# A change to a kernel

A Trainium2 kernel in Tile for eight cores. Each change is traced through the code before it is run; then its result is given, and at the end why.

## The inputs

From the reference program:

~~~python
kernel_name = 'mk_sandwich_d2_jaxref_r8_d471f6'
~~~

The reference program's inputs, by name, type and shape, before any split over the cores:

~~~text
L0_attn_x: bfloat16 [2, 1024, 128]
L0_attn_Wq: bfloat16 [128, 128]
L0_attn_Wk: bfloat16 [128, 128]
L0_attn_Wv: bfloat16 [128, 128]
L0_attn_Wproj: bfloat16 [128, 128]
L0_attn_bproj: bfloat16 [128]
L0_attn_Wpre: bfloat16 [128, 128]
L0_attn_bpre: bfloat16 [128]
L0_attn_pi: bfloat16 [1]
L0_ffn_router_weight: bfloat16 [8, 128]
L0_ffn_ff_pre_act_weight: bfloat16 [8, 512, 128]
L0_ffn_gate_weight: bfloat16 [8, 512, 128]
L0_ffn_ff_post_act_weight: bfloat16 [8, 128, 512]
L1_attn_Wq: bfloat16 [128, 128]
L1_attn_Wk: bfloat16 [32, 128]
L1_attn_Wv: bfloat16 [32, 128]
L1_attn_Wo: bfloat16 [128, 128]
L1_attn_E: bfloat16 [255, 8]
L1_ffn_fc1_A: bfloat16 [32, 128, 64]
L1_ffn_fc1_B: bfloat16 [32, 64, 512]
L1_ffn_fc2_A: bfloat16 [32, 512, 64]
L1_ffn_fc2_B: bfloat16 [32, 64, 128]
L1_ffn_fc1_logits: bfloat16 [32]
L1_ffn_fc2_logits: bfloat16 [32]
~~~

## The kernel

This version passes the check below. Parts that the changes do not touch are left out, as marked.

~~~python
import numpy as np
import ml_dtypes
from concourse import mybir
import concourse.bass as bass
AF = mybir.ActivationFunctionType
OP = mybir.AluOpType
AX = mybir.AxisListType
f32 = mybir.dt.float32
bf = mybir.dt.bfloat16
ALL = ("core_a", "core_b", "hbm")
GROUPS = [list(range(8))]
RS8 = float(1.0 / np.sqrt(8.0))
def input_shard_spec():
    return {
        "L0_attn_x": ("core_a", ("core_b", "hbm"), None),
        "L0_ffn_ff_pre_act_weight": (ALL, None, None),
        "L0_ffn_gate_weight": (ALL, None, None),
        "L0_ffn_ff_post_act_weight": (ALL, None, None),
        "L1_ffn_fc1_B": (None, None, ALL),
        "L1_ffn_fc2_A": (None, ALL, None),
    }
def _consts():
    p = np.arange(128)
    cb = np.zeros((128, 148), np.float32)
    cb[:, :128] = np.eye(128)
    cb[:, 128:144] = (p[:, None] // 8) == np.arange(16)[None]
    cb[:, 144:148] = (p[:, None] // 8) % 4 == np.arange(4)[None]
    ce = np.zeros((128, 1024), np.float32)
    v = np.arange(512)
    j = 254 - np.clip(v - 128, 0, 254)
    for half in range(2):
        ce[:, 512 * half:512 * (half + 1)] = (p[:, None] + 128 * half) == j[None]
    pc = np.zeros((8, 128, 8), np.float32)
    for r in range(8):
        qb = r % 4
# ... lines 36 to 40 left out
        for rr in range(1, 4):
            pc[r, :, 4 + rr] = qb + rr >= 4
    return cb.astype(ml_dtypes.bfloat16), ce.astype(ml_dtypes.bfloat16), pc
def kernel(tc, ins, outs):
    nc = tc.nc
# ... lines 46 to 49 left out
    pc_d = nc.inline_tensor(pcn, name="cst_core")
    idf_d = nc.inline_tensor(np.eye(128, dtype=np.float32), name="cst_idf")
    io_d = nc.inline_tensor(np.arange(512, dtype=np.float32)[None], name="cst_iota")
    pid = nc.partition_id()
    qb = pid % 4
    bat = pid // 4
    slots = [None] + [bat * 4 + (qb + rr) % 4 for rr in range(1, 4)]
    with tc.sbuf_pool(name="sb", bufs=1) as sb, tc.psum_pool(name="ps", bufs=1) as ps, \
            tc.tile_pool(name="dr", bufs=1, space=bass.MemoryType.DRAM) as dr:
        def mm(dt=f32):
            n = 512 if dt == f32 else 1024
            return ps.tile([128, n], dt, name="mm", tag="mm", bufs=3)
        def big(dt=f32):
            n = 1024 if dt == f32 else 2048
            return ps.tile([128, n], dt, name="S", tag="S", bufs=2)
        def ob():
            return ps.tile([128, 512], f32, name="O", tag="O", bufs=1)
        def tmp(shape, dt, name, bufs=2):
            return sb.tile(shape, dt, name=name, tag=name, bufs=bufs)
        def gather(dst, src):
            with tc.collective(replica_groups=GROUPS, shared_outs=[dst], sems=1) as cc:
                (recv,) = cc.sems
                inc = cc.remote_dma_broadcast_einops(dst, src, remote_sem=recv, repeat="R p f -> S p R f")
                cc.wait_inc(recv, inc, acquire=[dst])
        X = sb.tile([128, 2, 128], bf, name="X")
        x = ins["L0_attn_x"]
        nc.sync.dma_start(out=X[:], in_=x[0].rearrange("(n p) c -> p n c", p=128))
        cb = sb.tile([128, 148], bf, name="cb")
# ... lines 78 to 82 left out
        for k, e in (("Wq", nc.sync), ("Wk", nc.scalar), ("Wpre", nc.sync), ("Wv", nc.scalar)):
            W0[k] = sb.tile([128, 128], bf, name="W0" + k)
            e.dma_start(out=W0[k][:], in_=ins["L0_attn_" + k][:, :])
        bpre_r = sb.tile([1, 128], bf, name="bpre_r")
        nc.sync.dma_start(out=bpre_r[:], in_=ins["L0_attn_bpre"][:].unsqueeze(0))
        pib = sb.tile([128, 1], bf, name="pib")
        nc.sync.dma_start(out=pib[:], in_=ins["L0_attn_pi"][:].partition_broadcast(128))
        EW = sb.tile([128, 3, 4, 128], bf, name="EW")
        for i, k in enumerate(("ff_pre_act_weight", "gate_weight")):
            nc.sync.dma_start(out=EW[:, i], in_=ins["L0_ffn_" + k][0].rearrange("(n p) c -> p n c", p=128))
        nc.sync.dma_start(out=EW[:, 2], in_=ins["L0_ffn_ff_post_act_weight"][0].rearrange("h (n c) -> h n c", n=4))
        W0["Wproj"] = sb.tile([128, 128], bf, name="W0Wproj")
        nc.sync.dma_start(out=W0["Wproj"][:], in_=ins["L0_attn_Wproj"][:, :])
        rw_s = sb.tile([8, 128], bf, name="rw_s")
        nc.sync.dma_start(out=rw_s[:], in_=ins["L0_ffn_router_weight"][:, :])
        pc = sb.tile([128, 8], f32, name="pc")
        nc.sync.dma_start(out=pc[:], in_=pc_d[bass.ds(pid, 1)].rearrange("a p c -> p (a c)"))
        brow = sb.tile([128, 128], bf, name="brow")
        idf = sb.tile([128, 128], f32, name="idf")
        L1w = {k: sb.tile([rows, 128], bf, name="L1" + k) for k, rows in (("Wq", 128), ("Wk", 32), ("Wv", 32), ("Wo", 128))}
        Es = sb.tile([128, 2, 8], bf, name="Es")
        ce = sb.tile([128, 1024], bf, name="ce")
        A1 = sb.tile([128, 32, 64], bf, name="A1")
        B1 = sb.tile([128, 16, 64], bf, name="B1")
        A2 = sb.tile([64, 32, 64], bf, name="A2")
        B2 = sb.tile([128, 16, 128], bf, name="B2")
        lg = sb.tile([128, 2, 32], bf, name="lg")
        def touch(dsts, src):
            for d in dsts:
                nc.gpsimd.tensor_copy(d, src)
        def loads_b(src):
            touch([brow[0:1, 0:1], idf[0:1, 0:1], ce[0:1, 0:1]] + [L1w[k][0:1, 0:1] for k in L1w] + [lg[0:1, 0, 0:1], lg[0:1, 1, 0:1]], src)
            nc.sync.dma_start(out=brow[:], in_=ins["L0_attn_bproj"][:].partition_broadcast(128))
            nc.sync.dma_start(out=idf[:], in_=idf_d[:, :])
            for i in (1, 2):
                nc.sync.dma_start(out=lg[:, i - 1], in_=ins["L1_ffn_fc%d_logits" % i][:].partition_broadcast(128))
            for k in L1w:
                nc.sync.dma_start(out=L1w[k][:], in_=ins["L1_attn_" + k][:, :])
            nc.gpsimd.memset(Es[:], 0.0)
            nc.sync.dma_start(out=Es[:, 0], in_=ins["L1_attn_E"][0:128, :])
            nc.sync.dma_start(out=Es[0:127, 1], in_=ins["L1_attn_E"][128:255, :])
            nc.sync.dma_start(out=ce[:], in_=ce_d[:, :])
        def loads_c(src):
            touch([A1[0:1, 0, 0:1], B1[0:1, 0, 0:1], A2[0:1, 0, 0:1], B2[0:1, 0, 0:1]], src)
            nc.sync.dma_start(out=A1[:], in_=ins["L1_ffn_fc1_A"].rearrange("p i r -> i p r"))
            nc.sync.dma_start(out=B1[:], in_=ins["L1_ffn_fc1_B"].rearrange("(n a) r f -> (a r) n f", a=2))
            nc.sync.dma_start(out=A2[:], in_=ins["L1_ffn_fc2_A"].rearrange("p f r -> f p r"))
            nc.sync.dma_start(out=B2[:], in_=ins["L1_ffn_fc2_B"].rearrange("(n a) r f -> (a r) n f", a=2))
        nhalf = sb.tile([128, 2], f32, name="nhalf")
        nc.gpsimd.memset(nhalf[:], -0.5)
        warm = sb.tile([128, 512], bf, name="warm")
        nc.vector.memset(warm[:], 0.0)
        ones = sb.tile([1, 512], bf, name="ones")
        nc.gpsimd.memset(ones[:], 1.0)
        def rstd(var, n):
            ve = tmp([128, n], f32, "ve%d" % n, 3)
            nc.vector.tensor_scalar(ve[:], var, 1e-5, None, OP.add)
            rs = tmp([128, n], f32, "rs%d" % n, 3)
            nc.gpsimd.tensor_tensor(rs[:], ve[:], nhalf[:, 0:n], OP.pow)
            return rs
        def ln_stats(src):
            st = tmp([128, 6], f32, "st", 3)
            nc.vector.bn_stats(st[:], src)
            mv = tmp([128, 2], f32, "mv", 3)
            nc.vector.bn_aggr(mv[:], st[:])
            return mv[:, 0:1], rstd(mv[:, 1:2], 1)[:]
        def layernorm(dst, src):
            m, r = ln_stats(src)
            nc.vector.tensor_scalar(dst, src, m, r, OP.subtract, OP.mult)
        def ln_res_ln(y, res, x_new, x_ln):
            m, r = ln_stats(y)
            z = tmp([128, 128], f32, "z_res", 3)
            nc.vector.scalar_tensor_tensor(z[:], y, r, res, OP.mult, OP.add)
            layernorm(x_ln, z[:])
            mr = tmp([128, 1], f32, "mr", 3)
            nc.gpsimd.tensor_tensor(mr[:], m, r, OP.mult)
            nc.gpsimd.tensor_scalar(x_new, z[:], mr[:], None, OP.subtract)
        def adv(g, n=1):
            for _ in range(n):
                next(g, None)
        def drain(*gens):
            gens = list(gens)
            while gens:
                for g in list(gens):
                    try:
                        next(g)
                    except StopIteration:
                        gens.remove(g)
        def gseq(*gens):
            for g in gens:
                yield from g
        ET = mybir.EngineType
        ms = tc.manual_schedule(engines={ET.PE, ET.DVE, ET.Pool})
        ms.__enter__()
        def heat(dst, n):
            for _ in range(n):
                nc.tensor.matmul(dst, warm[:, 0:128], warm[:, 0:dst.shape[-1]], start=True, stop=True)
        wp = ob()
        heat(wp[:], 12)
        st = sb.tile([128, 2, 6], f32, name="st2")
        mv = sb.tile([128, 2, 2], f32, name="mv2")
        for t in range(2):
            nc.vector.bn_stats(st[:, t], X[:, t])
        for t in range(2):
            nc.vector.bn_aggr(mv[:, t], st[:, t])
        rs2 = rstd(mv[:, :, 1], 2)
        mskf = sb.tile([128, 4], f32, name="mskf")
        nc.vector.tensor_copy(mskf[:], msk4)
        xn = sb.tile([128, 2, 128], bf, name="xn")
        for t in range(2):
            nc.vector.tensor_scalar(xn[:, t], X[:, t], mv[:, t, 0:1], rs2[:, t:t + 1], OP.subtract, OP.mult)
        xnT = sb.tile([128, 4, 256], bf, name="xnT")
        p = mm(bf)
        for t in range(2):
            nc.tensor.transpose(p[:, t * 128:(t + 1) * 128], xn[:, t], ident)
        heat(wp[:], 1)
        nc.vector.tensor_copy(xnT[:, 0], p[:, 0:256])
        xnA = sb.tile([128, 8, 256], bf, name="xnA")
        gather(xnA[:], xnT[:, 0])
        Va = sb.tile([128, 8, 16, 9], bf, name="Va0")
        nc.gpsimd.memset(Va[:, 0:2], 1.0)
        nc.gpsimd.memset(Va[:, 2:8], 1.0)
        pis = sb.tile([128, 1], f32, name="pis")
        kT = sb.tile([128, 4, 256], bf, name="kT0")
        preT = sb.tile([128, 4, 256], bf, name="preT")
        EL = sb.tile([128, 8, 256], bf, name="EL")
        qz = sb.tile([128, 4, 256], bf, name="qz0")
        qT = sb.tile([128, 256], bf, name="qT0")
        preqs = sb.tile([128, 256], bf, name="preqs")
        xno = sb.tile([128, 2, 128], f32, name="xno")
        resid = sb.tile([128, 2, 128], f32, name="resid")
        def qzb(qt):
            for h in range(4):
                nc.vector.tensor_scalar(qz[:, h, qt * 128:(qt + 1) * 128], qT[:, qt * 128:(qt + 1) * 128], mskf[:, h:h + 1], None, OP.mult)
        def pre_mm(p, r):
            nc.tensor.matmul(p, bpre_r[:], ones[:, 0:256], start=True, stop=False)
            nc.tensor.matmul(p, W0["Wpre"][:], xnT[:, r], start=False, stop=True)
        def pre_act(p):
            th = tmp([128, 256], f32, "th", 2)
            nc.scalar.activation(th[:], p, AF.Tanh, scale=0.5)
            return th
        def pre_dve(p, th, r):
            nc.vector.scalar_tensor_tensor(preT[:, r], th[:], 1.0, p, OP.add, OP.mult)
        def v_mm(p, r):
            for t in range(2):
                nc.tensor.matmul(p[:, t * 128:(t + 1) * 128], xnT[:, r, t * 128:t * 128 + 128], W0["Wv"][:], start=True, stop=True)
        def v_dve(p, r):
            nc.vector.tensor_copy(Va[:, 2 * r:2 * r + 2, :, 0:8].rearrange("p n h d -> p (n h) d"), p[:, 0:256].rearrange("p (n d) -> p n d", d=8))
        def el_mm(p, r):
            for t in range(2):
                nc.tensor.matmul(p[:, t * 256:(t + 1) * 256], preT[:, r, t * 128:(t + 1) * 128], preT[:, 0], start=True, stop=True)
        def el_act(p, r):
            nc.scalar.activation(EL[:, 2 * r:2 * r + 2], p[:].rearrange("p (n q) -> p n q", n=2), AF.Exp, scale=pis[:])
        def rgen(r):
            p = mm()
            nc.tensor.matmul(p[:, 0:256], W0["Wk"][:], xnT[:, r], start=True, stop=True)
            pre_mm(p[:, 256:512], r)
            yield
            nc.vector.tensor_copy(kT[:, r], p[:, 0:256])
            th = pre_act(p[:, 256:512])
            yield
            pre_dve(p[:, 256:512], th, r)
            yield
            pv = mm()
            v_mm(pv, r)
            yield
            v_dve(pv, r)
            pe = mm()
            el_mm(pe, r)
            yield
            el_act(pe, r)
            yield
        pa = mm()
        nc.tensor.matmul(pa[:, 0:256], W0["Wq"][:], xnT[:, 0], start=True, stop=True)
        nc.tensor.matmul(pa[:, 256:512], W0["Wk"][:], xnT[:, 0], start=True, stop=True)
        nc.vector.tensor_scalar(qT[:], pa[:, 0:256], RS8, None, OP.mult)
        nc.scalar.copy(kT[:, 0], pa[:, 256:512])
        pb_ = mm()
        pre_mm(pb_[:, 0:256], 0)
        v_mm(pb_[:, 256:512], 0)
        th0 = pre_act(pb_[:, 0:256])
        WTo = sb.tile([128, 3, 4, 128], bf, name="WTo")
        gmp = {}
        def gm_t(i):
            gmp[i] = mm(bf)
            for c in range(4):
                nc.tensor.transpose(gmp[i][:, c * 128:(c + 1) * 128], EW[:, i, c], ident)
        def gm_e(i, act):
            src = gmp[i][:, 0:512].rearrange("p (n c) -> p n c", n=4)
            if act:
                nc.scalar.copy(WTo[:, i], src)
            else:
                nc.vector.tensor_copy(WTo[:, i], src)
        gm_t(0)
        gm_e(0, True)
        qzb(0)
        WA = sb.tile([128, 8, 1536], bf, name="WA")
        rwT = sb.tile([128, 8], f32, name="rwT")
        def g_router_w():
            p = mm(bf)
            nc.tensor.transpose(p[:, 0:8], rw_s[:], ident[0:8, 0:8])
            yield
            nc.vector.tensor_copy(rwT[:], p[:, 0:8])
        W1 = sb.tile([128, 4, 128], bf, name="W1")
        W2 = sb.tile([128, 4, 128], bf, name="W2")
        wse = []
        def g_l1ffn_lg():
            for i in range(2):
                mx = sb.tile([128, 1], f32, name="lmx%d" % i)
                nc.vector.reduce_max(mx[:], lg[:, i], AX.X)
                nmx = sb.tile([128, 1], f32, name="lnm%d" % i)
                nc.gpsimd.tensor_scalar(nmx[:], mx[:], -1.0, None, OP.mult)
                yield
                ex = sb.tile([128, 32], f32, name="lex%d" % i)
                sm = sb.tile([128, 1], f32, name="lsm%d" % i)
                nc.scalar.activation(ex[:], lg[:, i], AF.Exp, bias=nmx[:], accum_out=sm[:])
                yield
                rc = sb.tile([128, 1], f32, name="lrc%d" % i)
                nc.vector.reciprocal(rc[:], sm[:])
                w = sb.tile([128, 16], f32, name="lw%d" % i)
# ... lines 303 to 308 left out
        W12 = sb.tile([128, 8, 128], bf, name="W12")
        A1T = sb.tile([128, 16, 128], bf, name="A1T")
        A2T = sb.tile([128, 16, 64], bf, name="A2T")
        def g_l1ffn_w():
            for qr in range(2):
# ... lines 314 to 319 left out
                for j in range(8):
                    blk = qr * 8 + j
                    nc.scalar.activation(A1T[:, blk], p[:, j * 128:(j + 1) * 128], AF.Copy, scale=wse[0][:, blk:blk + 1])
                    if j % 2 == 1:
                        yield
# ... lines 325 to 329 left out
            for blk in range(16):
                nc.scalar.activation(A2T[:, blk], p[:, blk * 64:(blk + 1) * 64], AF.Copy, scale=wse[1][:, blk:blk + 1])
                if blk % 4 == 3:
                    yield
            W12o = sb.tile([128, 128], bf, name="W12o")
# ... lines 335 to 348 left out
        def g_l1ffn_w2():
            nc.gpsimd.tensor_copy(W1[:].rearrange("p j (a f) -> p (j a) f", a=2), W12[:, :, 0:64])
            W2t = sb.tile([128, 4, 128], bf, name="W2t")
            nc.gpsimd.tensor_copy(W2t[:].rearrange("p j (a f) -> p (j a) f", a=2), W12[:, :, 64:128])
            yield
            yield
            yield
            p = mm(bf)
            for j in range(4):
                nc.tensor.transpose(p[:, j * 128:(j + 1) * 128], W2t[:, j], ident)
            yield
            nc.vector.tensor_copy(W2[:], p[:, 0:512].rearrange("p (n c) -> p n c", n=4))
        WT1 = {"Wk": sb.tile([128, 4, 32], bf, name="L1Tk"), "Wqp": sb.tile([128, 4, 4, 8], bf, name="L1Tqp"),
               "Wqr": sb.tile([128, 16, 16, 8], bf, name="L1Tqr"), "Wv": sb.tile([128, 32], bf, name="L1Tv"),
               "Wo": sb.tile([128, 128], bf, name="L1To")}
        T = sb.tile([128, 496], bf, name="T")
        Tm = sb.tile([128, 240], bf, name="Tm")
        Tp = sb.tile([128, 240], bf, name="Tp")
        efar = sb.tile([128, 4], f32, name="efar")
        def g_l1attn_T():
            p = mm()
            for half in range(2):
                nc.tensor.matmul(p[0:8, :], Es[:, half], ce[:, 512 * half:512 * (half + 1)], start=half == 0, stop=half == 1)
            yield
            exs = sb.tile([8, 512], bf, name="exs")
            nc.vector.tensor_copy(exs[:], p[0:8, :])
            exd = dr.tile([8, 512], bf, name="exd")
            nc.sync.dma_start(out=exd[:], in_=exs[:])
            for i in range(16):
                nc.sync.dma_start(out=T[8 * i:8 * i + 8, :], in_=exd[:, 15 - i:15 - i + 496])
        def g_l1attn_E():
            ef = sb.tile([128, 4], f32, name="ef")
            nc.gpsimd.tensor_copy(ef[:, 0:1], T[:, 495:496])
            nc.gpsimd.tensor_copy(ef[:, 1:2], T[:, 0:1])
            t0 = sb.tile([128, 2], f32, name="t0")
            nc.gpsimd.tensor_tensor(t0[:, 0:1], ef[:, 0:1], pc[:, 0:1], OP.mult)
            nc.gpsimd.tensor_tensor(t0[:, 1:2], ef[:, 1:2], pc[:, 2:3], OP.mult)
            nc.gpsimd.tensor_scalar(Tm[:], T[:, 0:240], pc[:, 1:2], t0[:, 0:1], OP.mult, OP.add)
            nc.gpsimd.tensor_scalar(Tp[:], T[:, 256:496], pc[:, 3:4], t0[:, 1:2], OP.mult, OP.add)
            df = sb.tile([128, 1], f32, name="df")
            nc.gpsimd.tensor_tensor(df[:], ef[:, 1:2], ef[:, 0:1], OP.subtract)
            nc.gpsimd.tensor_scalar(efar[:], pc[:, 4:8], df[:], ef[:, 0:1], OP.mult, OP.add)
            yield
        def g_l1attn_w():
            for k, n in (("Wq", 128), ("Wk", 32), ("Wv", 32), ("Wo", 128)):
                p = mm(bf)
                nc.tensor.transpose(p[:, 0:n], L1w[k][:], ident[0:n, 0:n])
                yield
                if k == "Wk":
                    nc.vector.tensor_copy(WT1[k][:], p[:, 0:32].unsqueeze(1).to_broadcast([128, 4, 32]))
                elif k == "Wq":
                    t = sb.tile([128, 128], bf, name="L1Tq")
                    nc.vector.tensor_scalar(t[:], p[:, 0:n], RS8, None, OP.mult)
                    t2 = WT1["Wqp"]
                    nc.gpsimd.tensor_copy(t2[:], t[:].rearrange("p (g a d) -> p a g d", g=4, a=4))
                    for a in range(4):
                        nc.gpsimd.tensor_copy(WT1["Wqr"][:, 4 * a:4 * a + 4], t2[:, a].unsqueeze(2).to_broadcast([128, 4, 16, 8]))
                else:
                    nc.vector.tensor_copy(WT1[k][:], p[:, 0:n])
                yield
        def qk_mm(q):
            S = ps.tile([128, 2, 4, 128], f32, name="S", tag="S", bufs=2)
            qt, kt = q["qt"], q["kt"]
            nb = q["near"](qt, kt) if q["near"] else None
            for u, quad in enumerate(q["quads"]):
                rows = slice(32 * quad, 32 * quad + 32)
                nc.tensor.matmul(S[:, u], q["lhs"](qt, kt)[rows], q["qz"][rows, :, qt * 128:(qt + 1) * 128],
                                 start=True, stop=True)
            for u, quad in enumerate(q["quads"]):
                if nb is not None:
                    nb(S[:, u], quad)
                if q.get("sub") is not None:
                    nc.tensor.matmul(S[:, u], neg16[:], q["sub"][:, 4 * quad:4 * quad + 4], start=False, stop=True, skip_group_check=True)
                if q["EL"] == "pe":
                    nc.tensor.matmul(S[:, u], preT[:, kt // 2, (kt % 2) * 128:(kt % 2) * 128 + 128],
                                     preqs[:, qt * 128:(qt + 1) * 128].unsqueeze(1).to_broadcast([128, 4, 128]),
                                     start=False, stop=True, skip_group_check=True)
            return S
        def run_steps(steps, fa={}, fm={}, fb={}, late=0):
            n = len(steps)
            Ss, Ps, due = {}, {}, {}
            Oc = {}
            def qk(i):
                Ss[i] = qk_mm(steps[i])
            def av(i):
                q = steps[i]
                qt, kt = q["qt"], q["kt"]
                if q["first"]:
                    if qt in q["before"]:
                        q["before"][qt](Oc.get(qt - 1))
                    Oc[qt] = ob()[:, 0:144].rearrange("p (h d) -> p h d", d=9)
                P = Ps.pop(i)
                for u, quad in enumerate(q["quads"]):
                    for hq in range(4):
                        h = 4 * quad + hq
                        nc.tensor.matmul(Oc[qt][:, h], P[:, u, hq], q["v"](kt, h), start=q["first"] and u == 0 and hq == 0,
                                         stop=q["last"] and u == 1 and hq == 3, skip_group_check=True)
            nq = [0]
            Pq = {}
            def mul(i):
                q = steps[i]
                P = Pq.pop(i)
                P2 = tmp([128, 2, 4, 128], bf, "P2", 5)
                e = q["EL"][:, q["kt"], q["qt"] * 128:(q["qt"] + 1) * 128]
                (nc.gpsimd if q["pool"] else nc.vector).tensor_tensor(P2[:].rearrange("p u h q -> p (u h) q"), P[:].rearrange("p u h q -> p (u h) q"), e.unsqueeze(1).to_broadcast([128, 8, 128]), OP.mult)
                Ps[i] = P2
                due.setdefault(i + (4 if q["pool"] else 2), []).append(i)
            def upto(k):
                while nq[0] <= min(k, n - 1):
                    qk(nq[0])
                    nq[0] += 1
            upto(0 if late else 1)
            for i in range(n):
                for f in fa.get(i, ()):
                    f()
                q = steps[i]
                P = tmp([128, 2, 4, 128], bf, "P", 5)
                nc.scalar.activation(P[:], Ss.pop(i)[:], AF.Exp)
                for f in fm.get(i, ()):
                    f()
                upto(i + 1 if i < late else i + 2)
                if q["EL"] is not None and q["EL"] != "pe":
                    Pq[i] = P
                else:
                    Ps[i] = P
                    due.setdefault(i + 1, []).append(i)
                if i - 1 in Pq:
                    mul(i - 1)
                for j in sorted(due.pop(i, ())):
                    av(j)
                for f in fb.get(i, ()):
                    f()
            for k in sorted(Pq):
                mul(k)
            for k in sorted(due):
                for j in sorted(due[k]):
                    av(j)
            return Oc
        x1 = sb.tile([128, 2, 128], f32, name="x1")
        x1lT = sb.tile([128, 2, 128], bf, name="x1lT")
        gw = sb.tile([128, 2, 8], f32, name="gw")
        lrt = sb.tile([128, 2, 8], f32, name="lrt")
        t8t = sb.tile([128, 2, 8], f32, name="t8t")
        selt = sb.tile([128, 2, 8], f32, name="selt")
        okt = sb.tile([128, 2, 16], f32, name="okt")
        F = sb.tile([128, 16], bf, name="F")
        nc.gpsimd.memset(F[:], 0.0)
        onec = sb.tile([128, 1], bf, name="onec")
        nc.gpsimd.memset(onec[:], 1.0)
        neg16 = sb.tile([16, 128], bf, name="neg16")
        nc.gpsimd.memset(neg16[:], -1.0)
        flag = sb.tile([1, 1], mybir.dt.int32, name="flag")
        def l0_norm(O, qt=None):
            on = tmp([128, 16, 8], bf, "on")
            rec = tmp([128, 16], f32, "rec")
            nc.vector.reciprocal(rec[:], O[:, :, 8])
            if qt is not None:
                hi = tmp([128, 16], f32, "rechi")
                nc.gpsimd.tensor_scalar(okt[:, qt], rec[:], 1e-30, None, OP.is_ge)
                nc.gpsimd.tensor_scalar(hi[:], rec[:], 1e8, None, OP.is_le)
                nc.gpsimd.tensor_tensor(okt[:, qt], okt[:, qt], hi[:], OP.mult)
            nc.vector.tensor_tensor(on[:], O[:, :, 0:8], rec[:].unsqueeze(2).to_broadcast([128, 16, 8]), OP.mult)
            return on
        def g_ln_res_ln(y, res, x_new, x_ln):
            st = tmp([128, 6], f32, "st4", 4)
# ... lines 514 to 530 left out
        def g_l0_post(qt, on):
# ... lines 532 to 537 left out
            p = mm()
            nc.tensor.matmul(p[:, 0:128], onT[:], W0["Wproj"][:], start=True, stop=True)
            yield
            y = tmp([128, 128], f32, "y")
# ... lines 542 to 552 left out
            p = mm()
            nc.tensor.matmul(p[:, 0:8], xlT[:], rwT[:], start=True, stop=True)
            yield
            l = lrt[:, qt]
# ... lines 557 to 572 left out
        acc = sb.tile([128, 2, 128], f32, name="acc")
        def g_expert(qt, e):
# ... lines 575 to 577 left out
            else:
                P = big()
                pg, pp = P[:, 0:512], P[:, 512:1024]
            for c in range(4):
                nc.tensor.matmul(pg[:, c * 128:(c + 1) * 128], w[:, 1, c], x1lT[:, qt], start=True, stop=True)
            for c in range(4):
                nc.tensor.matmul(pp[:, c * 128:(c + 1) * 128], w[:, 0, c], x1lT[:, qt], start=True, stop=True)
            t = tmp([128, 512], f32, "tg", 3)
            h = tmp([128, 512], bf, "hg", 3)
            nc.scalar.activation(t[:], pg, AF.Silu)
            yield
            nc.vector.tensor_tensor(h[:], pp, t[:], OP.mult)
            yield
            pob = ob()
            po = pob[:, 0:128]
            for c in range(4):
                nc.tensor.matmul(po, h[:, c * 128:(c + 1) * 128], w[:, 2, c], start=c == 0, stop=c == 3)
            yield
            g = gw[:, qt, e:e + 1]
            if e == 0:
                nc.scalar.activation(acc[:, qt], po, AF.Copy, scale=g)
            else:
                t = tmp([128, 128], f32, "tacc", 3)
                nc.scalar.activation(t[:], po, AF.Copy, scale=g)
                nc.gpsimd.tensor_tensor(acc[:, qt], acc[:, qt], t[:], OP.add)
        def g_pipe(gens, lag):
            live = []
            gens = list(gens)
            k = 0
            while gens or live:
                if gens and k % lag == 0:
                    live.append(gens.pop(0))
                for g in list(live):
                    try:
                        next(g)
                    except StopIteration:
                        live.remove(g)
                k += 1
                yield
        ons = {}
        def mkstep0(i):
            qt, j = i // 16, i % 16
            kt, half = j // 2, j % 2
            return dict(qt=qt, kt=kt, quads=(2 * half, 2 * half + 1), near=None, qz=qz, EL="pe" if j in (3, 11) else EL,
                        lhs=lambda q_, kt: kT[:, kt // 2, (kt % 2) * 128:(kt % 2) * 128 + 128],
                        v=lambda kt, h: Va[:, kt, h], first=j == 0, last=j == 15,
                        before={1: lambda O: ons.__setitem__(0, l0_norm(O, 0))},
                        pool=i in (6, 9))
        def f_start():
            nc.vector.tensor_scalar(pis[:], pib[:], float(0.25 / np.sqrt(128.0)), None, OP.mult)
            pre_dve(pb_[:, 0:256], th0, 0)
            pe = mm()
            el_mm(pe, 0)
            el_act(pe, 0)
            nc.vector.tensor_scalar(preqs[:], preT[:, 0], pis[:], None, OP.mult)
            v_dve(pb_[:, 256:512], 0)
        rg = {r: rgen(r) for r in range(1, 4)}
        gT = g_l1attn_T()
        gE = g_l1attn_E()
        post0 = None
        def A(g, n=1):
            return lambda: adv(g, n)
        def f_resid():
            for t in range(2):
                nc.gpsimd.tensor_scalar(xno[:, t], X[:, t], mv[:, t, 0:1], rs2[:, t:t + 1], OP.subtract, OP.mult)
            nc.gpsimd.tensor_tensor(resid[:], xno[:], brow[:].unsqueeze(1).to_broadcast([128, 2, 128]), OP.add)
        hold = {}
        def f_post0():
            hold["p0"] = g_l0_post(0, ons[0])
        def P0(n):
            return lambda: adv(hold["p0"], n)
        c0 = gseq(rg[1], rg[2], rg[3], gT, g_router_w(), g_l1attn_w())
        from collections import defaultdict
        fa, fm, fb = defaultdict(list), defaultdict(list), defaultdict(list)
        fm[0] = [f_start]
        def f_copies():
            for r in range(1, 4):
                nc.vector.tensor_copy(xnT[:, r:r + 1], xnA[:, bass.ds(slots[r], 1)])
        fm[1].append(f_copies)
        for where, sl in ((fa, (3, 4, 6, 7, 9, 10)), (fb, (2, 3, 4, 5, 6, 7, 8, 9, 10)), (fm, (5, 8, 11))):
            for i in sl:
                where[i].append(A(c0))
        fb[0].append(lambda: gm_t(1))
        fb[1].append(lambda: (gm_e(1, False), gm_t(2)))
        fb[2].append(lambda: (gm_e(2, False), gather(WA[:], WTo[:].rearrange("p a n c -> p (a n c)"))))
        fb[5].append(lambda: loads_b(xnT[0:1, 1, 0:1]))
        fb[11].append(f_resid)
        fb[12].append(lambda: loads_c(WA[0:1, 0, 0:1]))
        fb[12].append(lambda: qzb(1))
        for i in range(12, 18):
            fa[i].append(A(c0))
            fb[i].append(A(c0))
        fb[18].append(lambda: (adv(c0, 20), f_post0()))
        for i in range(19, 31):
            fa[i].append(P0(1))
        gfl = g_l1ffn_lg()
        for i in range(19, 25):
            fb[i].append(A(gfl))
        fb[25].append(A(gE))
        exp0 = g_pipe([g_expert(0, e) for e in range(8)], 1)
        fb[31].append(lambda: (drain(hold["p0"]), adv(exp0)))
        Oc = run_steps([mkstep0(i) for i in range(32)], fa, fm, fb, late=3)
        on1 = l0_norm(Oc[1], 1)
        gf = g_l1ffn_w()
        post1 = g_l0_post(1, on1)
        for k in range(40):
            done = next(post1, "x") == "x"
            if next(exp0, "x") == "x":
                adv(gf)
                if done:
                    break
        x2 = sb.tile([128, 2, 128], f32, name="x2")
        x2l = sb.tile([128, 2, 128], bf, name="x2l")
        x2T = sb.tile([128, 2, 128], bf, name="x2T")
        KVr = sb.tile([128, 4, 328], bf, name="KVr")
        KV = KVr[:, 0]
        nc.gpsimd.memset(KV[:, 256:328], 1.0)
        qz1 = sb.tile([128, 4, 256], bf, name="qz1")
        qT1 = sb.tile([128, 256], bf, name="qT1")
        Qbd = sb.tile([128, 16, 256], bf, name="Qbd")
        def g_l1_in(qt):
# ... lines 699 to 705 left out
            p = mm()
            nc.tensor.matmul(p[:, 0:128], WT1["Wk"][:].rearrange("p a n -> p (a n)"), x2T[:, qt], start=True, stop=True)
            nc.tensor.matmul(p[:, 128:160], x2T[:, qt], WT1["Wv"][:], start=True, stop=True)
            yield
            nc.vector.tensor_copy(KV[:, qt * 128:qt * 128 + 128], p[:, 0:128])
            nc.vector.tensor_copy(KV[:, 256 + 36 * qt:292 + 36 * qt].rearrange("p (n d) -> p n d", d=9)[:, :, 0:8], p[:, 128:160].rearrange("p (n d) -> p n d", d=8))
        def g_l1_qz(qt, alloc):
            sl = slice(qt * 128, qt * 128 + 128)
            p = alloc()
            nc.tensor.matmul(p[:, 0:128], WT1["Wqp"][:].rearrange("p a g d -> p (a g d)"), x2T[:, qt], start=True, stop=True)
            yield
            nc.vector.tensor_copy(qT1[:, sl], p[:, 0:128])
            for half in range(2):
                for h in range(2 * half, 2 * half + 2):
                    nc.vector.tensor_scalar(qz1[:, h, sl], qT1[:, sl], mskf[:, h:h + 1], None, OP.mult)
                yield
        def g_l1_qbd(qt, alloc):
            sl = slice(qt * 128, qt * 128 + 128)
            for quad in range(4):
                p = alloc()
                for j in range(4):
                    nc.tensor.matmul(p[:, j * 128:(j + 1) * 128], WT1["Wqr"][:, 4 * quad + j].rearrange("p i d -> p (i d)"), x2T[:, qt], start=True, stop=True)
                yield
                nc.vector.tensor_tensor(Qbd[:, 4 * quad:4 * quad + 4, sl].rearrange("p h (g i) -> p h g i", i=16),
                                        p[:, 0:512].rearrange("p (h g i) -> p h g i", h=4, i=16),
                                        msk.unsqueeze(1).unsqueeze(1).to_broadcast([128, 4, 8, 16]), OP.mult)
        drain(g_pipe([g_expert(1, e) for e in range(8)], 1), gseq(g_l1_in(0), g_l1_qz(0, mm)))
        nc.scalar.activation(tmp([128, 1], f32, "dume")[:], nhalf[:, 0:1], AF.Exp)
        lb0 = g_l1_qbd(0, mm)
        for _ in g_l1_in(1):
# ... lines 736 to 738 left out
        KVa = sb.tile([128, 8, 328], bf, name="KVa")
        gather(KVa[:], KV)
        nearset = {0: {7: -1, 0: 0, 1: 1}, 1: {0: 0, 1: 1, 2: 2}}
        def near1(qt, kt):
            if kt not in nearset[qt]:
                return None
            r = nearset[qt][kt]
            def emit(Sk, quad):
                for gl in range(8):
                    gq = 8 * qt + gl
                    off = 128 * r - 16 * gq
                    if r == -1:
                        w = Tm[:, off + 240:off + 368]
                    elif r == 2:
                        w = Tp[:, off - 16:off + 112]
                    else:
                        w = T[:, off + 240:off + 368]
                    nc.tensor.matmul(Sk[:, :, gl * 16:(gl + 1) * 16], w, Qbd[:, 4 * quad:4 * quad + 4, gq * 16:(gq + 1) * 16],
                                     start=False, stop=True, skip_group_check=True)
            return emit
        kfar = sb.tile([128, 4, 256], bf, name="kfar")
        def lhs1(qt, kt):
            src = KVr if kt in nearset[qt] else kfar
            return src[:, kt // 2, (kt % 2) * 128:(kt % 2) * 128 + 128]
        def l1_norm(O):
            on = tmp([128, 4, 4, 8], bf, "on1")
            rec = tmp([128, 16], f32, "rec")
            nc.vector.reciprocal(rec[:], O[:, :, 8])
            nc.vector.tensor_tensor(on[:].rearrange("p g a d -> p a g d"), O[:, :, 0:8].rearrange("p (a g) d -> p a g d", a=4),
                                    rec[:].rearrange("p (a g) -> p a g", a=4).unsqueeze(3).to_broadcast([128, 4, 4, 8]), OP.mult)
            return on
        x3 = sb.tile([128, 2, 128], f32, name="x3")
        x3T = sb.tile([128, 2, 128], bf, name="x3T")
        def g_l1_post(qt, on, alloc):
            p = alloc(bf)
            nc.tensor.transpose(p[:, 0:128], on[:].rearrange("p g a d -> p (g a d)"), ident)
            yield
            onT = tmp([128, 128], bf, "onT")
            nc.vector.tensor_copy(onT[:], p[:, 0:128])
            yield
            p = alloc()
            nc.tensor.matmul(p[:, 0:128], onT[:], WT1["Wo"][:], start=True, stop=True)
            yield
            y = tmp([128, 128], f32, "y")
            nc.vector.tensor_copy(y[:], p[:, 0:128])
            xl = tmp([128, 128], bf, "xl3")
            yield from g_ln_res_ln(y[:], x2[:, qt], x3[:, qt], xl[:])
            yield
            p = alloc(bf)
            nc.tensor.transpose(p[:, 0:128], xl[:], ident)
            yield
            nc.vector.tensor_copy(x3T[:, qt], p[:, 0:128])
        seq = [[(k, f) for f in range(2) for k in (0, 1)] + [(k, f) for k in (2, 7, 3, 6, 4, 5) for f in range(2)],
               [(k, f) for k in (0, 3, 1, 4, 2, 5, 6, 7) for f in range(2)]]
        def mkstep1(i):
            qt, j = i // 16, i % 16
            kt, half = seq[qt][j]
            return dict(qt=qt, kt=kt, quads=(2 * half, 2 * half + 1), near=near1, qz=qz1, EL=None, lhs=lhs1,
                        v=lambda kt, h: KVr[:, kt // 2, 256 + 36 * (kt % 2) + 9 * (h % 4):256 + 36 * (kt % 2) + 9 * (h % 4) + 9],
                        first=j == 0, last=j == 15, before={1: lambda O: ons.__setitem__(2, l1_norm(O))}, pool=False)
        def f_remote(rr):
            nc.vector.tensor_copy(KVr[:, rr:rr + 1], KVa[:, bass.ds(slots[rr], 1)])
            nc.vector.tensor_scalar(kfar[:, rr], KVr[:, rr, 0:256], efar[:, rr:rr + 1], None, OP.add)
        def g_flags():
            sq = sb.tile([128, 256], bf, name="sq")
            nc.gpsimd.tensor_tensor(sq[:], preT[:, 0], preT[:, 0], OP.mult)
            nc.vector.reduce_max(F[:, 9:10], qT1[:], AX.X, apply_absolute_value=True)
            yield
            p = mm()
            for t in range(2):
                nc.tensor.matmul(p[:, t:t + 1], sq[:, t * 128:(t + 1) * 128], onec[:], start=True, stop=True)
            nc.vector.reduce_max(F[:, 10:11], KV[:, 0:256], AX.X, apply_absolute_value=True)
            yield
            nc.vector.tensor_copy(F[:, 12:14], p[:, 0:2])
            nc.vector.reduce_max(F[:, 11:12], Es[:].rearrange("p a d -> p (a d)"), AX.X, apply_absolute_value=True)
            s1 = sb.tile([128, 1], f32, name="okS")
            nc.vector.reduce_sum(s1[:], okt[:].rearrange("p a b -> p (a b)"), AX.X)
            nc.gpsimd.tensor_scalar(F[:, 8:9], s1[:], -1.0, 32.0, OP.mult, OP.add)
            nc.gpsimd.tensor_tensor(F[:, 0:8], selt[:, 0], selt[:, 1], OP.add)
            FA = sb.tile([128, 8, 16], bf, name="FA")
            gather(FA[:], F[:])
            for _ in range(4):
                yield
            fa2 = FA[:].rearrange("p r c -> p (r c)")
            p = mm()
            nc.tensor.matmul(p[0:1, 0:128], onec[:], fa2, start=True, stop=True)
            pt = mm(bf)
            nc.tensor.transpose(pt[:, 0:128], fa2, ident)
            yield
            rc_ = sb.tile([128, 1], f32, name="rcm")
            nc.vector.reduce_max(rc_[:], pt[:, 0:128], AX.X)
            fs = sb.tile([1, 16], f32, name="fs")
# ... lines 831 to 835 left out
            r3 = sb.tile([1, 16], f32, name="r3")
            nc.vector.reduce_max(r3[:], p[0:1, 0:128].rearrange("p (r c) -> p c r", c=16), AX.X)
            g = nc.gpsimd
            n1 = sb.tile([1, 4], f32, name="n1")
# ... lines 840 to 842 left out
            g.tensor_tensor(n1[:, 0:1], r3[:, 12:13], r3[:, 13:14], OP.add)
            g.tensor_scalar(n1[:, 0:1], n1[:, 0:1], pis[0:1, :], None, OP.mult)
            g.tensor_tensor(n1[:, 0:1], n1[:, 0:1], n1[:, 0:1], OP.mult)
            yield
# ... lines 847 to 850 left out
            ft = sb.tile([1, 1], f32, name="ft")
# ... lines 852 to 854 left out
        def f_post2():
            hold["p2"] = g_l1_post(0, ons[2], mm)
        fa = {3: [lambda: f_remote(1), lambda: f_remote(3), lambda: f_remote(2)]}
        fm = {0: [A(lb0)], 1: [A(lb0)]}
        fb = {}
        for i in range(4, 14):
            fb.setdefault(i, []).append(A(lq1))
        gw2 = gseq(g_l1ffn_w2(), g_flags())
        for i in range(14, 18):
            fb.setdefault(i, []).append(A(gw2, 2))
        fb.setdefault(18, []).append(f_post2)
        for i in range(18, 31):
            fb.setdefault(i, []).append(A(gw2))
        for i in range(19, 32):
            fb.setdefault(i, []).append(lambda: adv(hold["p2"]))
        Oc = run_steps([mkstep1(i) for i in range(32)], fa, fm, fb, late=3)
        on1 = l1_norm(Oc[1])
        drain(gw2)
        drain(hold["p2"])
        xo = sb.tile([128, 2, 128], bf, name="xo")
        ov = out.rearrange("b t c -> (b t) c").rearrange("(r n p) c -> n p r c", p=128, n=2)
        def g_ffn(qt):
            hT = tmp([128, 4, 128], bf, "hT")
            p = big()
            for j in range(4):
                nc.tensor.matmul(p[:, j * 128:(j + 1) * 128], W1[:, j], x3T[:, qt], start=True, stop=True)
            yield
            nc.scalar.activation(hT[:], p[:, 0:512].rearrange("p (n q) -> p n q", n=4), AF.Gelu_apprx_tanh)
# ... lines 883 to 894 left out
            gather(xall[:], xo[:, qt])
            (nc.sync if qt == 0 else nc.scalar).dma_start(out=ov[qt], in_=xall[:])
        def g_tail():
            yield from g_l1_post(1, on1, big)
            yield
            yield from g_ffn(1)
        drain(g_tail(), g_ffn(0))
        ms.__exit__(None, None, None)
        def guarded(step, n_steps, norm):
            res = {}
            for qt in range(2):
                steps = [dict(step(16 * qt + j), pool=False) for j in range(16)]
                for q in steps:
                    if q["EL"] is not None:
                        q["EL"] = "pe"
                M8 = tmp([128, 8, 16], f32, "M8", 1)
                for q in steps:
                    S = qk_mm(q)
# ... lines 913 to 915 left out
                    for u in range(2):
                        for hq in range(4):
                            c = 4 * u + hq
                            nc.tensor.transpose(p[:, c * 128:(c + 1) * 128], Sb[:, u, hq], ident)
                    h0 = 4 * q["quads"][0]
                    nc.vector.reduce_max(M8[:, q["kt"], h0:h0 + 8], p[:].rearrange("p (h k) -> p h k", h=8), AX.X)
                M = tmp([128, 16], bf, "Mb", 1)
                nc.vector.reduce_max(M[:], M8[:].rearrange("p k h -> p h k"), AX.X)
# ... lines 924 to 933 left out
                res[qt] = norm(run_steps(steps)[qt])
            return res
        def capacity():
            ex = tmp([128, 8], f32, "cex", 1)
            ss = tmp([128, 4], f32, "css", 1)
            w = sb.tile([128, 2, 8], f32, name="capw")
            v = sb.tile([128, 2, 8], f32, name="capv")
            for qt in range(2):
                nc.vector.tensor_scalar(ss[:, 0:1], t8t[:, qt, 0:1], -1.0, None, OP.mult)
                nc.scalar.activation(ex[:], lrt[:, qt], AF.Exp, bias=ss[:, 0:1])
                nc.vector.tensor_tensor(ex[:], ex[:], selt[:, qt], OP.mult)
                nc.vector.reduce_sum(ss[:, 1:2], ex[:], AX.X)
# ... lines 946 to 951 left out
            vT = sb.tile([16, 128], f32, name="vT")
            nc.vector.tensor_copy(vT[:], p[0:16, 0:128])
            vA = sb.tile([16, 8, 128], f32, name="vA")
            gather(vA[:], vT[:])
            vd = dr.tile([8, 8, 2, 128], f32, name="vd")
            for n in range(2):
                nc.sync.dma_start(out=vd[:, :, n, :], in_=vA[8 * n:8 * n + 8])
            io = sb.tile([128, 512], f32, name="io")
            nc.sync.dma_start(out=io[:], in_=io_d[0, :].partition_broadcast(128))
            own = sb.tile([128, 2, 4], f32, name="own")
            c1 = sb.tile([128, 512], f32, name="c1")
            c2 = sb.tile([128, 512], f32, name="c2")
            lt = sb.tile([128, 512], f32, name="lt")
            rk = sb.tile([128, 2, 8], f32, name="rk")
            rt = sb.tile([128, 1], f32, name="rt")
            for qt in range(2):
                for ch in range(4):
                    nc.vector.tensor_scalar(own[:, qt, ch:ch + 1], pc[:, 4:5], float(128 * qt - 512 * ch), None, OP.add)
            for e in range(8):
                for ch in range(4):
                    B = tmp([128, 512], f32, "capB", 2)
                    nc.sync.dma_start(out=B[:], in_=vd[e, 2 * ch:2 * ch + 2].rearrange("r n p -> (r n p)").partition_broadcast(128))
                    for qt in range(2):
# ... lines 975 to 980 left out
                        if ch == 0:
                            nc.vector.reduce_sum(rk[:, qt, e:e + 1], c1[:], AX.X)
                        else:
                            nc.vector.reduce_sum(rt[:], c1[:], AX.X)
                            nc.vector.tensor_tensor(rk[:, qt, e:e + 1], rk[:, qt, e:e + 1], rt[:], OP.add)
# ... lines 986 to 1014 left out
~~~

## The check

Each version is built for the chip and then run in the instruction-level simulator with its race detector on. The run must end, and the outputs must be finite and agree with the reference within bounds. A version can fail by a data race, a semaphore race, a deadlock, NaN or inf, wrong values, a read of memory that it has not written, or a refusal by the build. The simulator fills memory that was never written with NaN and refuses most reads of bytes that still belong to an earlier tile. Tile gives a tile its slot at its first write; tiles of one tag take their slots in the order in which the code first writes them, while other ready work may be reordered; a deadlock over slots is found when the kernel is built. The race detector takes semaphore waits and drains, with what follows from them, as order. Queue order serves between TensorE's matmuls and transposes, except in the row-tile case below; on another engine it does not order a compute instruction's write after an earlier compute instruction's read, whatever the distance. It also counts as data races, when nothing orders them, two engines on one PSUM bank and 32-partition quadrant, reads included; two matmuls from different row tiles of one tiling mode into one bank and quadrant; and two Pool instructions in which different Q7 cores both read or both write the same 16 partitions, the cores being counted from each operand's start partition. A wait on an engine's compute instruction covers its earlier compute instructions. Most reads of SBUF or PSUM bytes last written under another tensor's name are refused, padding included.

## Change 1, to the kernel above

~~~diff
--- before.py
+++ after.py
@@ -205,7 +205,6 @@
         pis = sb.tile([128, 1], f32, name="pis")
         kT = sb.tile([128, 4, 256], bf, name="kT0")
         preT = sb.tile([128, 4, 256], bf, name="preT")
-        EL = sb.tile([128, 8, 256], bf, name="EL")
         qz = sb.tile([128, 4, 256], bf, name="qz0")
         qT = sb.tile([128, 256], bf, name="qT0")
         preqs = sb.tile([128, 256], bf, name="preqs")
@@ -228,11 +227,6 @@
                 nc.tensor.matmul(p[:, t * 128:(t + 1) * 128], xnT[:, r, t * 128:t * 128 + 128], W0["Wv"][:], start=True, stop=True)
         def v_dve(p, r):
             nc.vector.tensor_copy(Va[:, 2 * r:2 * r + 2, :, 0:8].rearrange("p n h d -> p (n h) d"), p[:, 0:256].rearrange("p (n d) -> p n d", d=8))
-        def el_mm(p, r):
-            for t in range(2):
-                nc.tensor.matmul(p[:, t * 256:(t + 1) * 256], preT[:, r, t * 128:(t + 1) * 128], preT[:, 0], start=True, stop=True)
-        def el_act(p, r):
-            nc.scalar.activation(EL[:, 2 * r:2 * r + 2], p[:].rearrange("p (n q) -> p n q", n=2), AF.Exp, scale=pis[:])
         def rgen(r):
             p = mm()
             nc.tensor.matmul(p[:, 0:256], W0["Wk"][:], xnT[:, r], start=True, stop=True)
@@ -247,10 +241,6 @@
             v_mm(pv, r)
             yield
             v_dve(pv, r)
-            pe = mm()
-            el_mm(pe, r)
-            yield
-            el_act(pe, r)
             yield
         pa = mm()
         nc.tensor.matmul(pa[:, 0:256], W0["Wq"][:], xnT[:, 0], start=True, stop=True)
@@ -410,6 +400,8 @@
             S = ps.tile([128, 2, 4, 128], f32, name="S", tag="S", bufs=2)
             qt, kt = q["qt"], q["kt"]
             nb = q["near"](qt, kt) if q["near"] else None
+            if q["heat"]:
+                heat(S[:, 0].rearrange("p h q -> p (h q)"), q["heat"])
             for u, quad in enumerate(q["quads"]):
                 rows = slice(32 * quad, 32 * quad + 32)
                 nc.tensor.matmul(S[:, u], q["lhs"](qt, kt)[rows], q["qz"][rows, :, qt * 128:(qt + 1) * 128],
@@ -618,7 +610,7 @@
         def mkstep0(i):
             qt, j = i // 16, i % 16
             kt, half = j // 2, j % 2
-            return dict(qt=qt, kt=kt, quads=(2 * half, 2 * half + 1), near=None, qz=qz, EL="pe" if j in (3, 11) else EL,
+            return dict(qt=qt, kt=kt, quads=(2 * half, 2 * half + 1), near=None, heat=0, qz=qz, EL="pe",
                         lhs=lambda q_, kt: kT[:, kt // 2, (kt % 2) * 128:(kt % 2) * 128 + 128],
                         v=lambda kt, h: Va[:, kt, h], first=j == 0, last=j == 15,
                         before={1: lambda O: ons.__setitem__(0, l0_norm(O, 0))},
@@ -626,9 +618,6 @@
         def f_start():
             nc.vector.tensor_scalar(pis[:], pib[:], float(0.25 / np.sqrt(128.0)), None, OP.mult)
             pre_dve(pb_[:, 0:256], th0, 0)
-            pe = mm()
-            el_mm(pe, 0)
-            el_act(pe, 0)
             nc.vector.tensor_scalar(preqs[:], preT[:, 0], pis[:], None, OP.mult)
             v_dve(pb_[:, 256:512], 0)
         rg = {r: rgen(r) for r in range(1, 4)}
@@ -793,7 +782,7 @@
         def mkstep1(i):
             qt, j = i // 16, i % 16
             kt, half = seq[qt][j]
-            return dict(qt=qt, kt=kt, quads=(2 * half, 2 * half + 1), near=near1, qz=qz1, EL=None, lhs=lhs1,
+            return dict(qt=qt, kt=kt, quads=(2 * half, 2 * half + 1), near=near1, heat=0 if kt in nearset[qt] else 1, qz=qz1, EL=None, lhs=lhs1,
                         v=lambda kt, h: KVr[:, kt // 2, 256 + 36 * (kt % 2) + 9 * (h % 4):256 + 36 * (kt % 2) + 9 * (h % 4) + 9],
                         first=j == 0, last=j == 15, before={1: lambda O: ons.__setitem__(2, l1_norm(O))}, pool=False)
         def f_remote(rr):
~~~

### Trace

1. Hunks, in order.
 - Hunk 1 drops the SBUF tile `EL` [128, 8, 256] bf16, 4096 bytes per partition.
 - Hunk 2 drops `el_mm` and `el_act`, the latter the writer of `EL`.
 - Hunk 3 takes one `mm()` tile (tag "mm", bufs=3) and one yield out of `rgen`, six yields becoming five.
 - Hunk 4 adds in `qk_mm` a read of `q["heat"]` and an optional `heat` matmul into `S[:, 0]`, the first bank of an "S" tile.
 - Hunk 5 sets `EL="pe"` and `heat=0` for all 32 steps of layer 0.
 - Hunk 6 takes `pe = mm()`, `el_mm` and `el_act` out of `f_start`.
 - Hunk 7 gives layer 1 steps `heat` 0 or 1.

2. Hunks 1, 2 and 6: does a reader of `EL` remain? In `mkstep0` the name is replaced by the string "pe". `mul` indexes `q["EL"]`, but it is reached only through `Pq`, which is filled under `q["EL"] is not None and q["EL"] != "pe"`. Layer 0 now fails that test, and layer 1 has None. `Pq` stays empty, so no printed line uses the removed tile. The removed `mm()` tiles leave with their writers and readers together, so the tag's rotation keeps complete tiles.

3. Hunk 4, shapes and banks. `S` is [128, 2, 4, 128] f32: each `S[:, u]` has 512 fp32, 2 KiB, one bank. `heat` uses `dst.shape[-1]`, 512 after the rearrange, and `warm` is [128, 512], memset to 0.0 early. Output 128 x 512, stationary `warm[:, 0:128]`: legal. It has start=True, and the first real matmul on `S[:, 0]` also has start=True, so the heat product is overwritten. Does the full-array heat matmul collide with the 32-row matmul after it? The check names row tiles of one tiling mode; the heat is a 128-row matmul, and the two 32-row ones write different banks (u=0, u=1). The Trainium skill states that matmuls start and complete in program order, so the writes land in issue order. This closes.

4. Hunk 4, missing keys: `qk_mm` is also called from `guarded`, with `dict(step(16 * qt + j), pool=False)`. That copies the dict of `mkstep0` or `mkstep1`, and both carry `heat`. The key exists. The left-out parts of `guarded` are not needed for this.

5. Hunk 5: when is each `qk_mm` emitted against the writes of `preT` and `preqs`? The new path for every step is
 `nc.tensor.matmul(S[:, u], preT[:, kt // 2, ...], preqs[:, qt * 128:(qt + 1) * 128]...`.
 It moves the need for `preT` from the old `el_mm` (called after `pre_dve`) to the moment `qk(i)` is emitted. The call is `run_steps(..., late=3)`. Before the loop `upto(0 if late else 1)` gives upto(0), so qk(0) is emitted. Within trip i the order is fa, the Exp activation, fm, `upto(i + 1 if i < late else i + 2)`, then av, then fb.

6. First trip. qk(0): qt=0, kt=0, quads (0, 1), EL "pe". It reads `preT[:, 0, 0:128]` and `preqs[:, 0:128]`. Writers: `pre_dve(pb_[:, 0:256], th0, 0)` and `nc.vector.tensor_scalar(preqs[:], preT[:, 0], pis[:], ...)`, both inside `f_start`, with `fm[0] = [f_start]`. fm[0] runs in trip 0, after the loop has started and after the Exp of step 0. Is there an earlier writer? The printed lines between `preT = sb.tile(...)` and `run_steps` define `pre_dve` and `f_start` but call neither; no memset names `preT` or `preqs`. None of the left-out spans before the call lies in straight-line code that touches them: they are generator bodies or precede the tiles' creation.

7. Could the scheduler put `f_start` first? `tc.manual_schedule(engines={ET.PE, ET.DVE, ET.Pool})` is in force. Dependencies follow the order in which code is traced, so the later DVE write counts as a write after the read by qk(0). Besides, the Exp of step 0 reads the S tile that this matmul fills. So qk(0) reads bytes of two tiles that nothing has written. In the version before, step 0 was on the `EL` path and qk(0) did not touch them; the first "pe" step was i=3, emitted in trip 2 after `f_start`. The suspicion becomes a failure.

8. Later trips, for r=1. Advances of `c0`: fb[2] (1: K and pre matmuls), fa[3] (2: kT copy, tanh), fb[3] (3: `pre_dve` into `preT[:, 1]`). Trip 3 calls upto(5) after fm, emitting qk(4) and qk(5) with kt=2, reading `preT[:, 1]`. That comes before fb[3], so it is a second read of unwritten bytes. `kT[:, 1]` is in time, at fa[3].

9. r=2 and r=3. Advances continue: fa4, fb4 end rgen 1; fm5, fb5, fa6 (`pre_dve` of r=2); fb6, fa7; fb7, fm8, fb8 (`pre_dve` of r=3). qk(8) is emitted in trip 6 after fa6: in time. qk(12) is emitted in trip 10: in time. The loss of a yield in `rgen` only helps here.

10. Earlier av: "pe" steps go to `due[i + 1]`. av(4) runs in trip 5 and needs `Va[:, 2:4, ...]`, written by `v_dve` at fb[4] (fifth advance). In time. av(0) in trip 1 needs `v_dve(pb_[:, 256:512], 0)` from `f_start` in trip 0. In time. The P ring of 5 is not strained, since P is consumed one trip later.

11. Hunk 7: `nearset` is defined before `mkstep1` is called; heat runs on far tiles only, one matmul each, covered by step 3.

12. Weighing. The certain fault, met first, is qk(0) reading `preT` and `preqs` before `f_start`, followed by qk(4) and qk(5) reading `preT[:, 1]`. Both are independent of timing. The memory never written holds NaN, which would spread through Exp, but the read itself comes before that and is the first thing to be met. Whether the builder already objects to a tile read before its first write cannot be told from the lines; the fault is the same one. The forecast is a read of memory never written.

Verdict before the run: it reads memory that it has not written, or goes out of bounds (chance of passing: 3 in 100).

### Result

The version read memory that it had not written, or went out of bounds.

~~~text
concourse.bass_interp.WorkerFailure: Worker process crashed during simulation: 1 (exit code 1), 2 (exit code 1), 3 (exit code 1), 4 (exit code 1), 5 (exit code 1), 6 (exit code 1), 7 (exit code 1), 8 (exit code 1)
Worker 1 raised RuntimeError: Attempt to read data for sbuf tensor preT_201 (id: 45) accessed memory that's uninitialized
(The other workers' errors are in this exception's `raised`, and on stderr.)
~~~

## Trying a fix

Steps 6 and 7 found the fault in the message, which worker 1 reports for `preT_201` (id 45): `qk(0)` reads `preT` and `preqs` before `f_start`. Step 8 found the same slip in `qk(4)` and `qk(5)` on `preT[:, 1]`; both places are mended.

~~~diff
--- before.py
+++ after.py
@@ -639,10 +639,10 @@
         from collections import defaultdict
         fa, fm, fb = defaultdict(list), defaultdict(list), defaultdict(list)
-        fm[0] = [f_start]
+        f_start()
         def f_copies():
             for r in range(1, 4):
                 nc.vector.tensor_copy(xnT[:, r:r + 1], xnA[:, bass.ds(slots[r], 1)])
         fm[1].append(f_copies)
-        for where, sl in ((fa, (3, 4, 6, 7, 9, 10)), (fb, (2, 3, 4, 5, 6, 7, 8, 9, 10)), (fm, (5, 8, 11))):
+        for where, sl in ((fa, (3, 4, 6, 7, 9, 10)), (fb, (2, 4, 5, 6, 7, 8, 9, 10)), (fm, (3, 5, 8, 11))):
             for i in sl:
                 where[i].append(A(c0))
~~~

`f_start()` now precedes `qk(0)`. Advances at fb[2], fa[3] and fm[3] put `pre_dve` for r=1 before `upto(5)`; the total stays 18, and r=2 and r=3 keep their places. Three of these advances now go to later generators, so `g_l1attn_T` starts at fa[10], after `loads_b` at fb[5]. The first fault may still hide one in the `heat` matmuls or in the accuracy of the all-"pe" path. Neither looks likely. Chance of passing: 84 in 100.

The patched version passed the check.

The run confirms that the patched version passes (it was not run on a chip). The patch cures the fault and keeps the all-"pe" path. In `qk(0)` only the matmuls of `preT` with `preqs` now wait for `preqs`; the matmuls of `kT` with `qz` do not depend on `f_start`. By the code, an added advance of `c0` at `fm[2]` could replace the move to `fm[3]` (not run). Neither of the patch's two edits was run alone, so neither is proven on its own.

## Why change 1 failed

The rule, no read before a write, comes from the check and the message. In program order each operand's write has to be emitted before the step that reads it. In the kernel before the change, step 0 took the `EL` path, `el_mm` stood after `pre_dve`, and the first "pe" step, 3, was emitted in trip 2, after `f_start`. By the code a chip would multiply stale SBUF bytes into the scores (not run).

The trace in hindsight. Steps 5 and 6 decided it, and both hold: `upto(0)` precedes `fm[0]`, which held the only writers of `preT[:, 0]`. The recount agrees with steps 8 and 9 on the failing version: `pre_dve` for r=1 is the third advance of `c0`, at `fb[3]`; r=2 falls on `fa[6]` and r=3 on `fb[8]`, both in time. Step 7 rested in part on how the builder orders a later write against an earlier read, and step 12 left open whether the build objects first; the message shows that the build went through and the simulator refused the read. The second fault, of step 8, was never reported by a run of its own; in the patched version its write stands at `fm[3]`, ahead of `upto(5)`.

To carry over. When steps of a software pipeline switch to an operand that few steps used before, find for each newly switched step the trip that emits its first read, prologue included, and check that the operand's write is emitted earlier.
